# A change to a kernel

A Trainium2 kernel in raw Bass. Each change is traced through the code before it is run; then its result is given, and at the end why.

## The inputs

From the reference program:

~~~python
kernel_name = 'mk_gps_d1_gnn_r8_3eda02'
~~~

The reference program's inputs, by name, type and shape:

~~~text
x: float32 [6250, 256]
src: int32 [200000]
dst: int32 [200000]
L0_gnn_W: float32 [256, 256]
L0_gnn_att_src: float32 [8, 32]
L0_gnn_att_dst: float32 [8, 32]
L0_gnn_bias: float32 [256]
L0_mix_Wqkv: float32 [768, 256]
L0_mix_bqkv: float32 [768]
L0_mix_Wproj: float32 [256, 256]
L0_mix_bproj: float32 [256]
L0_mix_temperature: float32 [1, 8, 1, 1]
L0_ffn_gate_w: float32 [256, 16]
L0_ffn_gate_b: float32 [16]
L0_ffn_w1: float32 [16, 256, 512]
L0_ffn_b1: float32 [16, 512]
L0_ffn_w2: float32 [16, 512, 256]
L0_ffn_b2: float32 [16, 256]
L0_ffn_gamma: float32 [256]
L0_ffn_beta: float32 [256]
~~~

## The kernel

This version passes the check below. Parts that the changes do not touch are left out, as marked.

~~~python
from contextlib import ExitStack
import concourse.bass as bass
from concourse import mybir
F32 = mybir.dt.float32
BF16 = mybir.dt.bfloat16
I32 = mybir.dt.int32
U32 = mybir.dt.uint32
ALU = mybir.AluOpType
ACT = mybir.ActivationFunctionType
AXX = mybir.AxisListType.X
RMAX = bass.bass_isa.ReduceOp.max
P = 128
# ... lines 13 to 16 left out
C = D // H
# ... lines 18 to 21 left out
TILES_PER_CHUNK = 4
CHUNK = TILES_PER_CHUNK * P
CHUNKS = 392
STEPS = CHUNKS + BLOCKS - 1
# ... lines 26 to 47 left out
R = 4
# ... lines 49 to 59 left out
assert CHUNKS * CHUNK >= E and CHUNKS == OCT * (T - 1)
def wait(eng, sem, value):
    if isinstance(value, int) and value <= 0:
        return
    eng.wait_ge(sem, value)
# ... lines 65 to 70 left out
def ring(eng, count, slots, body):
    for j in range(slots):
        body(j, j)
    with eng.Fori(1, count // slots) as i:
        for j in range(slots):
            body(i * slots + j, j)
def ring_peeled(eng, count, slots, body):
    ring(eng, count - slots, slots, body)
    for j in range(slots):
        body(count - slots + j, j)
def moments(dve, mv, st):
    m, v = mv[:, :, 0], mv[:, :, 1]
    dve.tensor_tensor(m, st[:, :, 1], st[:, :, 4], ALU.subtract)
    dve.tensor_tensor(st[:, :, 0], st[:, :, 2], st[:, :, 5], ALU.add)
    dve.drain()
    dve.tensor_tensor(v, m, m, ALU.mult)
    dve.drain()
    dve.tensor_scalar(v, v, 0.25, None, ALU.mult)
    dve.tensor_tensor(m, st[:, :, 1], st[:, :, 4], ALU.add)
    dve.drain()
    dve.scalar_tensor_tensor(out=v, in0=st[:, :, 0], scalar=1.0 / D, in1=v, op0=ALU.mult, op1=ALU.add)
    dve.tensor_scalar(m, m, 0.5, None, ALU.mult)
    dve.drain()
def bcast_rows(ap, n):
    return ap.unsqueeze(0).broadcast_to([P, n])
def gps_layer(nc, x, src, dst, gnn_W, att_src, att_dst, gnn_bias, Wqkv, bqkv, Wproj, bproj, temperature,
              gate_w, gate_b, w1, b1, w2, b2, gamma, beta, out):
    top = ExitStack()
    def sb(name, shape, dt=F32, ctx=None):
        return (ctx or top).enter_context(nc.sbuf_tensor(name, shape, dt))
    def ps(name, shape, ctx):
        return ctx.enter_context(nc.psum_tensor(name, shape, F32))
    def sem(name, ctx=None):
        return (ctx or top).enter_context(nc.semaphore(name))
    with top:
        node_rows = nc.dram_tensor("node_rows", (T * P, ROW), F32).ap()
        qn_dram = nc.dram_tensor("qn_dram", (TQ * P, D), F32).ap()
        src_pad = nc.dram_tensor("src_pad", (CHUNKS, CHUNK), I32).ap()
        dst_pad = nc.dram_tensor("dst_pad", (CHUNKS, CHUNK), I32).ap()
        dst_bc = nc.dram_tensor("dst_bc", (4 * P, CHUNK), BF16).ap()
        slot_x = nc.dram_tensor("slot_x", ((SPARE + 1) * SLOT_ROWS, D), F32).ap()
        slot_y = nc.dram_tensor("slot_y", (SLOT_TILES * SLOT_ROWS, D), F32).ap()
        b1_cols = nc.dram_tensor("b1_cols", (NEXP, P, FF // P), F32).ap()
        resid = sb("resid", [P, T, D])
# ... lines 115 to 120 stand in the diff
        ident_bf = sb("ident_bf", [P, P], BF16)
        adm_parts = sb("adm_parts", [P, T, 3, 2 * H], BF16)
        b_gnn = sb("b_gnn", [P, D])
        acc = sb("acc", [P, T, ROW])
        early = ExitStack()
        wp_t = sb("wp_t", [P, 2, D], ctx=early)
        b_proj = sb("b_proj", [P, D], ctx=early)
        mix_w = sb("mix_w", [P, FCH, H, C], ctx=early)
        w_far = sb("w_far", [P, 2, P], ctx=early)
        w_lin = sb("w_lin", [P, 2, P], ctx=early)
        w_gram = sb("w_gram", [P, 2, P], ctx=early)
        k_col = sb("k_col", [P, 2], ctx=early)
        v_col = sb("v_col", [P, 2], ctx=early)
        c_col = sb("c_col", [P, 1], ctx=early)
        sel_sum = sb("sel_sum", [P, FEAT], ctx=early)
        sel_far = sb("sel_far", [P, P], ctx=early)
        head_ones = sb("head_ones", [P, P], ctx=early)
        W_Q = D + 2 * H
        HT = FEAT // 2
        GK = HT + 1
# ... lines 141 to 150 stand in the diff
        b_qkv = sb("b_qkv", [P, 3 * D], ctx=setup)
        ss_scale = sb("ss_scale", [P, 2 * H], ctx=setup)
        nrm_scale = sb("nrm_scale", [P, 2 * H], ctx=setup)
        mv = sb("mv", [P, T, 2], ctx=setup)
        rstd = sb("rstd", [P, T], ctx=setup)
        nmr = sb("nmr", [P, T], ctx=setup)
        a_s = sb("a_s", [P, T, H], ctx=setup)
        meet = sb("meet", [P, FCH + 1, C], ctx=setup)
        tg_sb = [sb(f"tg_sb{i}", [P, GK + P + 1], ctx=setup) for i in range(2)]
        with ExitStack() as c:
            raw = sb("raw", [P, 6, D], ctx=c)
            raw_w = sb("raw_w", [P, 2, D], ctx=c)
            raw_p = sb("raw_p", [P, 2, D], ctx=c)
            gw_t = sb("gw_t", [P, 2, D], ctx=c)
            att_bd = sb("att_bd", [P, 2, 2 * H], ctx=c)
            zrow = sb("zrow", [P, D], ctx=c)
            temp_b = sb("temp_b", [P, H], ctx=c)
            pad_i = sb("pad_i", [P, CHUNK], I32, ctx=c)
            pad_s = sb("pad_s", [P, CHUNK], I32, ctx=c)
            iota_i = sb("iota_i", [P, P], I32, ctx=c)
            iota_ci = sb("iota_ci", [P, 1], I32, ctx=c)
            b1_raw = sb("b1_raw", [NEXP * FF // P, P], ctx=c)
            b1_t = sb("b1_t", [P, NEXP * FF // P], ctx=c)
            st6 = sb("st6", [P, T, 6], ctx=c)
            once = sb("once", [P, 2 * C], ctx=c)
            p_meet = ps("s1_pmeet", [P, 512], c)
            pt = [ps(f"s1_pt{i}", [P, 512], c) for i in range(2)]
            pw = ps("s1_pw", [P, 512], c)
            x_zeroed = sem("x_zeroed", c)
            x_in = [sem(f"x_in{i}", c) for i in range(4)]
            x_rest_in = sem("x_rest_in", c)
            w_in = sem("w_in", c)
            b_in = sem("b_in", c)
            att_zeroed = sem("att_zeroed", c)
            att_in = sem("att_in", c)
            pads_set = sem("pads_set", c)
            scratch_out = sem("scratch_out", c)
            ident_ready = sem("ident_ready", c)
            turned = sem("turned", c)
            copied = sem("copied", c)
            b1_out = sem("b1_out", c)
            watt_ready = sem("watt_ready", c)
            iotas = sem("iotas", c)
            var_ready = sem("var_ready", c)
# ... lines 195 to 207 left out
            def _(sp):
# ... lines 209 to 222 left out
                    for k, a in enumerate((att_src, att_dst)):
                        sp.dma_start(att_bd[p0:p0 + C, h // 4, k * H + h:k * H + h + 1],
                                     a[h:h + 1, :].rearrange("a c -> c a")).then_inc(att_in, 16)
                sp.wait_ge(pads_set, 3)
                full = E // CHUNK
                rest = E - full * CHUNK
                for lst, pad, pads in ((src, src_pad, pad_s), (dst, dst_pad, pad_i)):
                    sp.dma_start(pad[0:full, :], lst[0:full * CHUNK].rearrange("(a b) -> a b", b=CHUNK)).then_inc(scratch_out, 16)
                    sp.dma_start(pad[full:full + 1, 0:rest], lst[full * CHUNK:E].unsqueeze(0)).then_inc(scratch_out, 16)
                    sp.dma_start(pad[full:full + 1, rest:CHUNK], pads[0:1, 0:CHUNK - rest]).then_inc(scratch_out, 16)
                    sp.dma_start(pad[full + 1:CHUNKS, :], pads[0:CHUNKS - full - 1, :]).then_inc(scratch_out, 16)
                sp.dma_start(slot_x[SPARE * SLOT_ROWS:(SPARE + 1) * SLOT_ROWS, :].rearrange("(t p) f -> p t f", p=P),
                             zrow[:].unsqueeze(1).broadcast_to([P, SLOT_ROWS // P, D])).then_inc(scratch_out, 16)
                for t in range(T, TQ):
                    sp.dma_start(qn_dram[t * P:(t + 1) * P, :], zrow[:]).then_inc(scratch_out, 16)
                sp.wait_ge(scratch_out, (9 + TQ - T) * 16)
                sp.wait_ge(copied, len(turns) + 1)
                sp.dma_start(b1_cols.rearrange("e p c -> p e c"), b1_t[:].rearrange("p (e c) -> p e c", e=NEXP)).then_inc(b1_out, 16)
                sp.wait_ge(b1_out, 16)
            @block.gpsimd
            def _(pool):
                pool.memset(ident[:], 0.0)
                pool.memset(ones[:], 1.0)
                pool.memset(valid[:], 1.0)
                pool.iota(iota_i[:], [[1, P]], base=0, channel_multiplier=0)
                pool.iota(iota_ci[:], [[1, 1]], base=0, channel_multiplier=1).then_inc(iotas, 1)
                pool.drain()
                pool.affine_select(out=ident[:], in_=ident[:], compare_op=ALU.not_equal, fill=1.0, base=0,
                                   pattern=[[-1, P]], channel_multiplier=1).then_inc(ident_ready, 1)
                pool.affine_select(out=valid[:], in_=valid[:], compare_op=ALU.is_ge, fill=0.0, base=N - 1,
                                   pattern=[[-P, T]], channel_multiplier=-1)
                for ap, vec, n in ((b_qkv, bqkv, 3 * D), (b_proj, bproj, D), (b_gnn, gnn_bias, D)):
                    pool.dma_start(ap[:], bcast_rows(vec, n)).then_inc(b_in, 16)
                pool.dma_start(temp_b[:], bcast_rows(temperature.rearrange("a h b c -> (a h b c)"), H)).then_inc(b_in, 16)
            @block.vector
            def _(dve):
                dve.memset(resid[:, NFULL:T, :], 0.0).then_inc(x_zeroed, 1)
                dve.memset(att_bd[:], 0.0).then_inc(att_zeroed, 1)
                dve.memset(pad_s[:], 0).then_inc(pads_set, 1)
                dve.memset(pad_i[:], PAD_DST).then_inc(pads_set, 1)
                dve.memset(zrow[:], 0.0).then_inc(pads_set, 1)
                dve.memset(ss_scale[:, 0:H], SCALE * SCALE)
                dve.memset(ss_scale[:, H:2 * H], 1.0)
                dve.memset(nrm_scale[:, H:2 * H], SCALE)
                dve.wait_ge(iotas, 1)
# ... lines 268 to 273 stand in the diff
                    dve.tensor_reduce(once[:, half * C:(half + 1) * C], ident[:].rearrange("p (j i) -> p i j", i=C), AXX, ALU.add)
                dve.memset(head_ones[:], 0.0)
                dve.memset(c_col[:], SCALE ** 4 * C_COEF)
                dve.drain()
                for j in range(HALF):
                    dve.memset(head_ones[j * C:(j + 1) * C, j * C:(j + 1) * C], 1.0)
                base = once[:, 0:1]
                dve.tensor_tensor(sel_sum[:].rearrange("p (d i) -> p d i", i=C), once[:, 0:C].unsqueeze(1).broadcast_to([P, DIAGS - 1, C]),
                                  bass.AP(base.tensor, base.offset, [[base.ap[0][0], P], [1, DIAGS - 1], [1, C]]), ALU.add).then_inc(sel_built, 1)
                id4 = ident[:].rearrange("p (j a b) -> p j a b", j=HALF, a=2)
                far4 = sel_far[:].rearrange("p (j a b) -> p j a b", j=HALF, a=2)
                for a in range(2):
                    dve.tensor_tensor(far4[:, :, a, :], id4[:, :, 0, :], id4[:, :, 1, :], ALU.add)
                dve.tensor_tensor(meet[:, FCH, :], once[:, 0:C], once[:, DIAGS - 1:DIAGS - 1 + C], ALU.add)
                for t in range(T):
                    if t % (NFULL // 4) == 0 and t < NFULL:
                        dve.wait_ge(x_in[t // (NFULL // 4)], 16)
                    if t == NFULL:
                        dve.wait_ge(x_rest_in, 16)
                    dve.bn_stats(st6[:, t, :], resid[:, t, :])
                dve.drain()
                moments(dve, mv, st6)
                dve.tensor_scalar(rstd[:], mv[:, :, 1], LN_EPS, None, ALU.add).then_inc(var_ready, 1)
                dve.wait_ge(std_ready, 1)
                dve.reciprocal(rstd[:], rstd[:])
                dve.drain()
                dve.scalar_tensor_tensor(out=nmr[:], in0=mv[:, :, 0], scalar=-1.0, in1=rstd[:], op0=ALU.mult, op1=ALU.mult)
                dve.wait_ge(b_in, 4 * 16)
                dve.tensor_scalar(nrm_scale[:, 0:H], temp_b[:], SCALE * SCALE, None, ALU.mult)
                dve.wait_ge(meet_turned, 1)
                dve.tensor_copy(meet[:, 0:FCH, :], p_meet[:, 0:FCH * C].rearrange("p (m i) -> p m i", i=C))
                dve.drain()
                dve.tensor_scalar(meet[0:C, 0, :], meet[0:C, 0, :], -0.5, None, ALU.mult)
            @block.tensor
            def _(pe):
                pe.wait_ge(ident_ready, 1)
                pe.wait_ge(sel_built, 1)
                for m in range(FCH):
                    mm = pe.transpose(p_meet[:, m * C:(m + 1) * C], sel_sum[0:C, m * P:(m + 1) * P], ident[0:C, 0:C])
                mm.then_inc(meet_turned, 1)
                pe.wait_ge(w_in, 5 * 16)
                for n, (a, _) in enumerate(turns):
                    if n >= 2:
                        pe.wait_ge(copied, n - 1)
                    pe.transpose(pt[n % 2][:, 0:P], a, ident[:]).then_inc(turned, 1)
# ... lines 319 to 346 left out
        with ExitStack() as c:
# ... lines 348 to 375 left out
            ones_set = sem("ones_set", c)
# ... lines 377 to 399 left out
            def _(act):
                def normalise(t, s):
                    act.activation(xn[s][:], resid[:, bass.ds(t, 1), :].rearrange("p a f -> p (a f)"), ACT.Identity,
                                   bias=nmr[:, bass.ds(t, 1)], scale=rstd[:, bass.ds(t, 1)]).then_inc(xn_ready, 1)
                def take_xt(t, s):
                    act.wait_ge(xt_in_psum, t + 1)
                    wait(act, projected, t - 1)
                    act.copy(xt[s][:], p_t[:, 0:D].rearrange("p (a b) -> p a b", a=2)).then_inc(xt_ready, 1)
                def body(t, s):
                    act.wait_ge(projected, t + 1)
                    wait(act, row_out[s], (t - s) * 8)
# ... lines 411 to 414 left out
                    act.activation(sq[:], qk[s][:], ACT.Square).then_inc(squared, 1)
# ... lines 416 to 421 left out
                    wait(act, summed, t - 1)
                    act.activation(vm[s][:], v[s][:], ACT.Copy, scale=mask[s][:])
                    act.wait_ge(k_ready, t + 1)
                    act.activation(km[s][:].rearrange("p (h e) -> p h e", h=H), kk[s][:, :, 0:C], ACT.Copy,
                                   scale=mask[s][:]).then_inc(masked, 1)
# ... lines 427 to 437 left out
            def _(pe):
# ... lines 439 to 443 left out
                def turn(t, s):
                    pe.wait_ge(xn_ready, t + 1)
                    wait(pe, xt_ready, t)
# ... lines 447 to 458 left out
                def body(t, s):
                    pe.wait_ge(xt_ready, t + 1)
                    wait(pe, row_ready, t)
                    wait(pe, qkv_taken, t)
# ... lines 463 to 489 left out
            def _(dve):
# ... lines 491 to 502 left out
                def body(t, s):
                    first = isinstance(t, int) and t == 0
                    dve.wait_ge(projected, t + 1)
                    wait(dve, masked, t - 1)
                    wait(dve, pool_feats, t - 1)
# ... lines 508 to 510 left out
                    if not first:
                        wait(dve, summed, t - 2)
# ... lines 513 to 531 left out
                    wait(dve, summed, t - 1)
# ... lines 533 to 556 left out
            def _(pool):
                def body(t, s):
                    pool.wait_ge(k_ready, t + 1)
                    wait(pool, q_out[s], (t - s) * 8)
                    pool.tensor_tensor(qst[s][:].rearrange("p (h e) -> p h e", h=H), qk[s][:, 0:D].rearrange("p (h e) -> p h e", h=H),
                                       inv[s][:, 0:H].unsqueeze(2).broadcast_to([P, H, C]), ALU.mult).then_inc(q_ready, 1)
                    wait(pool, summed, t - 1)
# ... lines 564 to 581 left out
        with ExitStack() as c:
            fd = sb("fd", [1, CHUNKS], I32, ctx=c)
            fdf = sb("fdf", [1, CHUNKS], ctx=c)
            ci = sb("ci", [1, CHUNKS], I32, ctx=c)
            cf = sb("cf", [1, CHUNKS], ctx=c)
            scol = sb("scol", [P, G4], ctx=c)
            cmp = sb("cmp", [P, G4, CHUNKS], ctx=c)
# ... lines 589 to 591 left out
            cidx = sb("cidx", [P, G4], I32, ctx=c)
            needcol = sb("needcol", [P, G4], ctx=c)
            d_rows = [sb(f"d_rows{i}", [P, CHUNK], I32, ctx=c) for i in range(G4)]
# ... lines 595 to 608 left out
            b_turned = sem("b_turned", c)
            rows_in = [sem(f"rows_in{i}", c) for i in range(G4)]
            rows_ready = sem("rows_ready", c)
            rows_turned = sem("rows_turned", c)
            lists_ready = sem("lists_ready", c)
            rows_taken = sem("rows_taken", c)
            dst_out = sem("dst_out", c)
            gmax_part = sem("gmax_part", c)
            gmax_ready = sem("gmax_ready", c)
            block = c.enter_context(nc.Block())
            @block.sync
            def _(sp):
                sp.dma_start(fd[:], dst_pad[:, 0:1].rearrange("c a -> a c"), allow_slow_non_contiguous=True).then_inc(first_in, 16)
                for g in range(G4):
                    sp.wait_ge(rows_taken, g + 1)
                    sp.dma_start(dst_bc[g * P:(g + 1) * P, :], d_bf[g][:]).then_inc(dst_out, 16)
                sp.wait_ge(dst_out, G4 * 16)
            @block.gpsimd
            def _(pool):
                pool.iota(ci[:], [[1, CHUNKS]], base=0, channel_multiplier=0).then_inc(chunk_nr, 1)
                pool.wait_ge(gmax_part, 1)
                pool.partition_all_reduce(gmax_all[:], gmax[:], P, RMAX).then_inc(gmax_ready, 1)
                pool.wait_ge(b_ready, 1)
                for g in range(G4):
                    pool.indirect_dma_start(d_rows[g][:], None, dst_pad, bass.IndirectOffsetOnAxis(ap=cidx[:, g:g + 1], axis=0)).then_inc(rows_in[g], 16)
            @block.vector
            def _(dve):
                dve.tensor_reduce(gmax[:], a_s[:].rearrange("p t h -> p h t"), AXX, ALU.max).then_inc(gmax_part, 1)
                dve.wait_ge(first_in, 16)
                dve.wait_ge(chunk_nr, 1)
                dve.tensor_scalar(fd[:], fd[:], P.bit_length() - 1, None, ALU.arith_shift_right)
                dve.tensor_copy(cf[:], ci[:])
                for g in range(G4):
                    dve.tensor_scalar(scol[:, g:g + 1], iota_col[:], float(g * P), None, ALU.add)
                dve.drain()
                dve.tensor_copy(fdf[:], fd[:])
                dve.drain()
                dve.tensor_tensor(fdf[:], fdf[:], cf[:], ALU.add).then_inc(g_ready, 1)
                dve.wait_ge(g_spread, 1)
                for g in range(G4):
                    dve.tensor_scalar(cmp[:, g, 1:CHUNKS], p_g[:, 1:CHUNKS], scol[:, g:g + 1], None, ALU.is_le)
                dve.drain()
                dve.tensor_reduce(ccol[:], cmp[:, :, 1:CHUNKS], AXX, ALU.add)
                dve.drain()
# ... lines 653 to 659 stand in the diff
                dve.tensor_tensor(shift[:], adm[:, :, 0:H], gmax_all[:].unsqueeze(1).broadcast_to([P, T, H]), ALU.add)
                dve.memset(acc[:], 0.0)
                dve.drain()
                dve.scalar_tensor_tensor(out=adm[:, :, H:2 * H], in0=shift[:], scalar=SLOPE, in1=shift[:], op0=ALU.mult, op1=ALU.max)
                dve.drain()
                for part in range(3):
                    dve.tensor_copy(adm_parts[:, :, part, :], adm[:])
                    dve.drain()
                    if part < 2:
                        dve.tensor_tensor(adm[:], adm[:], adm_parts[:, :, part, :], ALU.subtract)
                        dve.drain()
                dve.wait_ge(b_turned, 1)
                dve.tensor_scalar(blk_row, p_b[0:1, :], float(T - 1), None, ALU.min)
                dve.tensor_copy(need_row, p_need[C:C + 1, :])
                for g in range(G4):
                    dve.wait_ge(rows_in[g], 16)
                    wait(dve, rows_turned, g)
                    dve.drain()
                    dve.tensor_copy(d_f[:], d_rows[g][:])
                    dve.drain()
                    dve.tensor_scalar(d_f[:], d_f[:], b128[:, g:g + 1], float(P), ALU.subtract, ALU.min).then_inc(rows_ready, 1)
                    dve.drain()
                    dve.tensor_scalar(d_bf[g][:].rearrange("c (u p) -> c u p", u=TILES_PER_CHUNK),
                                      d_f[:].rearrange("c (p u) -> c u p", u=TILES_PER_CHUNK), -1.0, None, ALU.max).then_inc(rows_taken, 1)
                    dve.wait_ge(rows_turned, g + 1)
                    dve.tensor_scalar(dst_t[:, g * P:(g + 1) * P, :].rearrange("p s u -> p u s"), p_d[:].rearrange("p (u s) -> p u s", u=4),
                                      -1.0, None, ALU.max).then_inc(lists_ready, 1)
            @block.tensor
            def _(pe):
                pe.wait_ge(g_ready, 1)
                pe.matmul(p_g[:, 0:CHUNKS], ones[0:1, :], fdf[:], start=True, stop=True).then_inc(g_spread, 1)
                pe.wait_ge(b_ready, 1)
                for g in range(G4):
                    for bank, at, col in ((p_b, 0, bcol), (p_need, C, needcol)):
                        mm = pe.matmul(bank[at:at + 1, g * P:(g + 1) * P], col[:, g:g + 1], ident[:], start=True, stop=True)
                mm.then_inc(b_turned, 1)
                for g in range(G4):
                    pe.wait_ge(rows_ready, g + 1)
                    wait(pe, lists_ready, g)
                    d3 = d_f[:].rearrange("c (p u) -> c u p", u=TILES_PER_CHUNK)
                    for u in range(TILES_PER_CHUNK):
                        mm = pe.transpose(p_d[:, u * P:(u + 1) * P], d3[:, u, :], ident[:])
                    mm.then_inc(rows_turned, 1)
        setup.close()
        TC = TILES_PER_CHUNK
        with ExitStack() as c:
# ... lines 706 to 711 stand in the diff
            lg = [sb(f"lg{i}", [P, TC, H], ctx=c) for i in range(2)]
            qs = sb("qs", [P, GT4, D], ctx=c)
            q_t = [sb(f"q_t{i}", [P, GW], ctx=c) for i in range(2)]
            q_gram = [sb(f"q_gram{i}", [P, GW], ctx=c) for i in range(2)]
            r_norm = [sb(f"r_norm{i}", [P, GW], ctx=c) for i in range(2)]
            feat = [sb(f"qfeat{i}", [P, GW], ctx=c) for i in range(FR)]
            y_t = [sb(f"y_t{i}", [P, GW], ctx=c) for i in range(2)]
            p_m = [ps(f"p_m{i}", [P, 512], c) for i in range(2)]
            p_scr = [ps(f"p_scr{i}", [P, GW], c) for i in range(SCR)]
            p_y = ps("p_y", [P, GW], c)
            p_sp = [ps(f"p_sp{i}", [P, 512], c) for i in range(2)]
            q_in = sem("q_in", c)
            act_filled = sem("act_filled", c)
            act_freed = sem("act_freed", c)
            dve_filled = sem("dve_filled", c)
            dve_freed = sem("dve_freed", c)
            feat_used = sem("feat_used", c)
            y_summed = sem("y_summed", c)
            y_scaled = sem("y_scaled", c)
            idx_in = [sem(f"idx_in{i}", c) for i in range(R)]
            chunks_in = sem("chunks_in", c)
            gather_opened = sem("gather_opened", c)
            gathered = [sem(f"gathered{i}", c) for i in range(R)]
            sel_ready = sem("sel_ready", c)
            dst_in = [sem(f"dst_in{i}", c) for i in range(R)]
            sel_t_ready = sem("sel_t_ready", c)
            dst_spread = sem("dst_spread", c)
            logit_ready = sem("logit_ready", c)
            weight_ready = sem("weight_ready", c)
            msg_ready = sem("msg_ready", c)
            msg_summed = sem("msg_summed", c)
            acc_added = sem("acc_added", c)
            block = c.enter_context(nc.Block())
            def rounds(eng, body):
                for k in range(SPAN):
                    body(k, k, 0, None)
                with eng.Fori(1, GROUPS_Q) as i:
                    for k in range(SPAN):
                        body(i * SPAN + k, k, i, i - 1)
                for k in range(OCT):
                    body(GROUPS_Q * SPAN + k, k, None, GROUPS_Q - 1)
                with eng.Fori(GROUPS_Q * SPAN // OCT + 1, STEPS // OCT) as i:
                    for k in range(OCT):
                        body(i * OCT + k, k, None, None)
# ... lines 756 to 765 left out
            def bank_free(pe, n, name):
# ... lines 767 to 769 left out
                if old in by_act:
                    wait(pe, act_freed, act_count(n - back, old))
                else:
                    wait(pe, dve_freed, dve_count(n - back, old))
            def slot(name):
                return squared.index(name) % FR
            def slot_free(act, n, name):
                f = squared.index(name)
                old, back = (f - FR, 0) if f >= FR else (max(range(f, NF, FR)), 1)
                wait(act, feat_used, (n - back) * NF + (old + 1))
            def p_e(j):
                return p_sp[j % 2][:, 0:TC * 2 * H]
            def chunk_in(ch, j):
                return (ch - j) * (16 * TC // R) + 16 * TC
            @block.gpsimd
            def _(pool):
                def last_use(ch):
                    return pool.value_load(first_row[0:1, bass.ds(ch - (R - 1), 1)], min_val=1, max_val=STEPS)
                def body(ch, j, done):
                    if done is not None:
                        pool.wait_ge(msg_ready, done)
                    pool.wait_ge(idx_in[j], (ch - j) * (16 // R) + 16)
                    pool.sem_inc(gather_opened, 1)
                    for u in range(TC):
                        pool.indirect_dma_start(rows_g[:, j, u, :], None, node_rows,
                                                bass.IndirectOffsetOnAxis(ap=idx[j][:, u:u + 1], axis=0)).then_inc(gathered[j], 16)
                for j in range(R):
                    body(j, j, None)
                with pool.Fori(1, CHUNKS // R) as i:
                    done = [last_use(i * R + j) for j in range(R)]
                    for j in range(R):
                        body(i * R + j, j, done[j])
            @block.sync
            def _(sp):
                def fetch(ch, j):
                    sp.dma_start(idx[j][:], src_pad[bass.ds(ch, 1), :].rearrange("a (p u) -> (a p) u", u=TC)).then_inc(idx_in[j], 16)
                def arrived(ch, j):
                    sp.wait_ge(gathered[j], chunk_in(ch, j))
                    sp.sem_inc(chunks_in, 1)
                for j in range(R):
                    fetch(j, j)
                for j in range(R):
                    arrived(j, j)
                    fetch(R + j, j)
                with sp.Fori(1, CHUNKS // R - 1) as i:
                    for j in range(R):
                        arrived(i * R + j, j)
                        fetch(i * R + R + j, j)
                for j in range(R):
                    arrived(CHUNKS - R + j, j)
            @block.scalar
            def _(act):
                def load(n):
# ... lines 823 to 828 stand in the diff
                def take_norm(n, g):
                    act.wait_ge(act_filled, act_count(n, f"N{g}"))
                    act.activation(r_norm[g][:], bank(f"N{g}")[:], ACT.Identity, bias=c_col[:]).then_inc(act_freed, 1)
                def square(n, name):
                    act.wait_ge(act_filled, act_count(n, name))
                    slot_free(act, n, name)
                    act.activation(feat[slot(name)][:], bank(name)[:], ACT.Square).then_inc(act_freed, 1)
                def square_pairs(n, g, m):
                    for h in range(HALF):
                        square(n, f"P{g}{m}{h}")
                def query(n, k):
                    if k == 0:
                        take_queries(n, 0)
                        take_queries(n, 1)
                        load(n + 1)
                    elif k == 1:
                        square_pairs(n, 0, 0)
                    elif k == 2:
                        square_pairs(n, 0, 1)
                    elif k == 3:
                        take_norm(n, 0)
                    elif k == 4:
                        square_pairs(n, 0, 2)
                        take_norm(n, 1)
                    elif k == 5:
                        square_pairs(n, 0, 3)
                    elif k == 6:
                        square(n, "S0")
                    elif k in (7, 8):
                        square_pairs(n, 1, k - 7)
                    elif k in (10, 11):
                        square_pairs(n, 1, k - 8)
                    elif k == 12:
                        square(n, "S1")
                def body(s, k, n, last):
                    j = k % R
# ... lines 865 to 887 stand in the diff
                    dve.tensor_tensor(sel[j][:], iota_bf[:].unsqueeze(1).broadcast_to([P, TC, P]),
                                      d.unsqueeze(2).broadcast_to([P, TC, P]), ALU.is_equal).then_inc(sel_ready, 1)
                def block_of(s):
                    return dve.value_load(blk_row[0:1, bass.ds(s, 1)], min_val=0, max_val=T - 1)
                def accumulate(s, j, b):
                    a = acc[:, bass.ds(b, 1), :].rearrange("p a f -> p (a f)")
                    dve.wait_ge(msg_summed, s + 1)
                    dve.tensor_tensor(a, a, p_m[j % 2][:, 0:ROW], ALU.add).then_inc(acc_added, 1)
                def add_mix(n, t2):
                    dve.wait_ge(dve_filled, dve_count(n, f"O{t2}"))
                    r = resid[:, bass.ds(n * GT4 + 2 * t2, 2), :]
                    dve.tensor_tensor(r, r, bank(f"O{t2}")[:].rearrange("p (t f) -> p t f", t=2), ALU.add).then_inc(dve_freed, 1)
                    dve.drain()
                    dve.tensor_tensor(r, r, b_proj[:].unsqueeze(1).broadcast_to([P, 2, D]), ALU.add)
                def times_gram(n, g):
                    dve.wait_ge(dve_filled, dve_count(n, f"G{g}"))
                    dve.scalar_tensor_tensor(out=q_gram[g][:], in0=bank(f"G{g}")[:], scalar=k_col[:, g:g + 1], in1=q_t[g][:],
                                             op0=ALU.add, op1=ALU.mult).then_inc(dve_freed, 1)
                def invert_norm(n, g):
                    dve.wait_ge(act_freed, act_count(n, f"N{g}"))
                    dve.reciprocal(r_norm[g][:], r_norm[g][:])
                def scale_y(n, g):
                    dve.wait_ge(y_summed, n * 2 + (g + 1))
                    dve.scalar_tensor_tensor(out=y_t[g][:], in0=p_y[:], scalar=v_col[:, g:g + 1], in1=r_norm[g][:],
                                             op0=ALU.add, op1=ALU.mult).then_inc(y_scaled, 1)
                def query(k, n, last):
                    if last is not None and k == 0:
                        add_mix(last, 0)
                        if not (isinstance(last, int) and last == GROUPS_Q - 1):
                            add_mix(last, 1)
                    if n is None:
                        return
                    if k == 2:
                        times_gram(n, 0)
                    elif k == 3:
                        times_gram(n, 1)
                    elif k == 4:
                        invert_norm(n, 0)
                    elif k == 5:
                        invert_norm(n, 1)
                    elif k == 9:
                        scale_y(n, 0)
                    elif k == 14:
                        scale_y(n, 1)
                def body(s, k, n, last):
                    j = k % R
                    if not (isinstance(s, int) and s < 2):
                        b = block_of(s - 2)
                    need = dve.value_load(need_row[0:1, bass.ds(s, 1)], min_val=1, max_val=CHUNKS)
                    slot = (need - 1) & (R - 1)
                    j1 = (j + 1) % R
                    select(s + 1, j1)
                    dve.wait_ge(chunks_in, need)
                    dve.wait_ge(dst_spread, s + 1)
                    g3 = rows_g[:, bass.ds(slot, 1), :, :].rearrange("p a u f -> p (a u) f")
                    pe3 = p_e(j).rearrange("p (u a) -> p u a", u=TC)
                    l = lg[j % 2]
                    dve.tensor_tensor(l[:], g3[:, :, D:ROW], pe3[:, :, 0:H], ALU.add)
                    dve.drain()
                    dve.scalar_tensor_tensor(out=l[:], in0=l[:], scalar=SLOPE, in1=l[:], op0=ALU.mult, op1=ALU.max)
                    dve.drain()
                    dve.tensor_tensor(l[:], l[:], pe3[:, :, H:2 * H], ALU.subtract).then_inc(logit_ready, 1)
                    if not (isinstance(s, int) and s < 2):
                        accumulate(s - 2, j - 2, b)
                    query(k, n, last)
# ... lines 953 to 961 stand in the diff
                for s in (STEPS - 2, STEPS - 1):
                    dve.drain()
                    accumulate(s, s % R, block_of(s))
                dve.drain()
            @block.tensor
            def _(pe):
                def block_of(s):
                    return pe.value_load(blk_row[0:1, bass.ds(s, 1)], min_val=0, max_val=T - 1)
                def spread(s, j, b):
                    wait(pe, logit_ready, s - 1)
                    pe.wait_ge(sel_t_ready, s + 1)
                    for u in range(TC):
                        for part in range(3):
                            mm = pe.matmul(p_e(j)[:, u * 2 * H:(u + 1) * 2 * H], sel_t[j][:, u * P:(u + 1) * P],
                                           adm_parts[:, bass.ds(b, 1), part, :].rearrange("p a f -> p (a f)"), start=(part == 0), stop=(part == 2))
                    mm.then_inc(dst_spread, 1)
                def aggregate(s, j):
                    wait(pe, acc_added, s - 1)
                    pe.wait_ge(msg_ready, s + 1)
                    pe.wait_ge(sel_ready, s + 1)
                    for u in range(TC):
                        mm = pe.matmul(p_m[j % 2][:, 0:ROW], sel[j][:, u, :], msg[j % 2][:, u, :], start=(u == 0), stop=(u == TC - 1))
                    mm.then_inc(msg_summed, 1)
                def turn_queries(n, g):
                    if g == 0:
                        pe.wait_ge(q_in, n * 16 + 16)
                    bank_free(pe, n, f"T{g}")
                    for t in range(GT4):
                        mm = pe.transpose(bank(f"T{g}")[:, t * P:(t + 1) * P], qs[:, t, g * P:(g + 1) * P], ident[:])
                    mm.then_inc(act_filled, 1)
                def sum_pairs(n, g, m):
                    pe.wait_ge(act_freed, act_count(n, f"T{g}"))
                    for h in range(HALF):
                        name = f"P{g}{m}{h}"
                        rows = slice(h * C, (h + 1) * C)
                        bank_free(pe, n, name)
                        pe.matmul(bank(name)[:], sel_sum[rows, m * P:(m + 1) * P], q_t[g][rows, :], start=True, stop=True).then_inc(act_filled, 1)
                def weigh(n, g, m):
                    if m == 0:
                        wait(pe, y_scaled, n * 2 + g)
                    for h in range(HALF):
                        name = f"P{g}{m}{h}"
                        pe.wait_ge(act_freed, act_count(n, name))
                        pe.matmul(p_y[h * C:(h + 1) * C, :], mix_w[:, m, g * HALF + h, :], feat[slot(name)][:], start=(m == 0), stop=False,
# ... lines 1006 to 1085 left out
        early.close()
# ... lines 1087 to 1090 left out
        places = sb("places", [P, 2, T], I32, ctx=late)
        y_places = sb("y_places", [P, 2, T], I32, ctx=late)
        exp_row = sb("exp_row", [1, P], I32, ctx=late)
        tile_row = sb("tile_row", [1, P], I32, ctx=late)
        g_b = sb("g_b", [P, D], ctx=late)
        be_b = sb("be_b", [P, D], ctx=late)
        with ExitStack() as c:
# ... lines 1098 to 1120 left out
            offs_i = sb("offs_i", [1, NEXP], I32, ctx=c)
            ti = sb("ti", [P, NEXP], I32, ctx=c)
# ... lines 1123 to 1172 left out
            def _(dve):
                def scale(ph):
# ... lines 1175 to 1177 left out
                def residual(ph):
# ... lines 1179 to 1185 left out
                    if ph + AHEAD < PHASES:
                        scale(ph + AHEAD)
# ... lines 1188 to 1203 left out
                for ph in range(AHEAD):
                    scale(ph)
# ... lines 1206 to 1212 left out
                def choose(ph):
# ... lines 1214 to 1227 left out
                    for k in range(2):
                        dve.tensor_tensor(oh[k][:, span, :], idf[:, span, k:k + 1].broadcast_to([P, TP, NEXP]),
                                          iota_row[:, 0:NEXP].unsqueeze(1).broadcast_to([P, TP, NEXP]), ALU.is_equal)
# ... lines 1231 to 1287 left out
                dve.tensor_tensor(used[:], ends[:, NEXP - 1:NEXP], iota_col[:], ALU.is_gt)
                dve.drain()
                dve.tensor_scalar(ecmp[:], base[:], iota_col[:], None, ALU.is_le)
# ... lines 1291 to 1298 left out
                dve.scalar_tensor_tensor(out=begin[:], in0=begin[:], scalar=float(SPARE), in1=iota_col[:], op0=ALU.subtract, op1=ALU.add)
# ... lines 1300 to 1325 left out
            def _(act):
                def body(u, s):
                    act.wait_ge(x_turned, u + 1)
                    wait(act, logits, u - 1)
# ... lines 1330 to 1339 left out
            def _(pe):
                def turn(u, s):
                    pe.wait_ge(xl_ready, 2 * u + 2)
                    wait(pe, xt_ready, u - 1)
# ... lines 1344 to 1347 left out
                def gate(u, s):
                    pe.wait_ge(xt_ready, u + 1)
                    if u % (TP // 2) == 0:
                        wait(pe, logits_taken, u // (TP // 2) - 1)
# ... lines 1352 to 1358 left out
                def rank(ph):
                    pe.wait_ge(tri_ready, 1)
                    pe.wait_ge(cnt_ready, ph + 1)
                    wait(pe, places_ready, ph - 1)
                    c2 = cnt[:].rearrange("p t e -> p (t e)")
                    pe.matmul(p_r[ph % 2][:, 0:PC], tri[:], c2, start=True, stop=True)
                    pe.matmul(p_r[ph % 2][:, PC:2 * PC], ones[:], c2, start=True, stop=True).then_inc(ranked, 1)
# ... lines 1366 to 1380 left out
            def _(pool):
                pool.affine_select(out=tri[:], in_=ones[:], compare_op=ALU.is_ge, fill=0.0, base=-1,
                                   pattern=[[1, P]], channel_multiplier=-1).then_inc(tri_ready, 1)
                def bias(ph):
# ... lines 1385 to 1388 left out
                for ph in range(AHEAD):
                    bias(ph)
                for ph in range(PHASES):
                    if ph + AHEAD < PHASES:
                        bias(ph + AHEAD)
# ... lines 1394 to 1400 left out
        with ExitStack() as c:
# ... lines 1402 to 1427 left out
            def _(sp):
                def body(t, s):
                    e = sp.value_load(exp_row[0:1, bass.ds(t, 1)], min_val=0, max_val=NEXP - 1)
                    q = sp.value_load(tile_row[0:1, bass.ds(t, 1)], min_val=0, max_val=SPARE)
                    wait(sp, x_turned, t - WR + 1)
                    sp.dma_start(xs[s][:], slot_x[bass.ts(q, SLOT_ROWS), :].rearrange("(p a) f -> p a f", a=HALVES)).then_inc(x_in[s], 16)
                    wait(sp, y_ready, t - WR + 1)
# ... lines 1435 to 1442 left out
            def _(pe):
                def turn(t, s):
                    pe.wait_ge(x_in[s], (t - s) * (16 // WR) + 16)
                    wait(pe, xt_ready, t)
# ... lines 1447 to 1451 left out
                def first(t, s):
                    pe.wait_ge(w_in[s], w_loaded(t, s))
                    pe.wait_ge(xt_ready, t + 1)
                    wait(pe, ht_ready, t - 1)
# ... lines 1456 to 1460 left out
                def second(t, s):
                    pe.wait_ge(ht_ready, t + 1)
                    wait(pe, y_ready, t - 1)
# ... lines 1464 to 1478 left out
            def _(act):
                def body(t, s):
                    act.wait_ge(hidden, t + 1)
                    act.wait_ge(w_in[s], w_loaded(t, s))
                    wait(act, y_in_psum, t - 1)
                    for m in range(KF):
                        a = act.activation(ht[s % 2][:, m, :], p_h[s % 2][:, m * SLOT_ROWS:(m + 1) * SLOT_ROWS], ACT.Relu, bias=ba[s][:, m:m + 1])
# ... lines 1486 to 1488 left out
            def _(dve):
                def turned(t, s):
                    dve.wait_ge(x_turned, t + 1)
                    wait(dve, hidden, t - 1)
                    dve.tensor_copy(xst[s % 2][:].rearrange("p k r -> p (k r)"), p_x[:]).then_inc(xt_ready, 1)
                def body(t, s):
# ... lines 1495 to 1498 left out
                    wait(dve, y_out[s % 2], (t - s % 2) * 8)
# ... lines 1500 to 1512 left out
        with ExitStack() as c:
# ... lines 1514 to 1528 left out
            def _(pool):
                for t in range(BLOCKS):
                    wait(pool, ya_used, t - YR + 1)
# ... lines 1532 to 1606 left out
~~~

## The check

Each version is built for the chip and then run in the instruction-level simulator with its race detector on. The run must end, and the outputs must be finite and agree with the reference within bounds. A version can fail by a data race, a semaphore race, a deadlock, NaN or inf, wrong values, a read of memory that it has not written, or a refusal by the build. The simulator fills memory that was never written with NaN and refuses most reads of bytes that still belong to an earlier tile.

## Change 1, to the kernel above

~~~diff
--- before.py
+++ after.py
@@ -115,6 +115,7 @@
         ident = sb("ident", [P, P])
         iota_row = sb("iota_row", [P, P])
         iota_col = sb("iota_col", [P, 1])
+        iota_neg = sb("iota_neg", [P, 1])
         ones = sb("ones", [P, P])
         valid = sb("valid", [P, T])
         iota_bf = sb("iota_bf", [P, P], BF16)
@@ -141,10 +142,10 @@
         G4 = 4
         SP_ = G4 * P
         dst_t = sb("dst_t", [P, SP_, TILES_PER_CHUNK], BF16, ctx=early)
-        tables = sb("tables", [C + 1, SP_], I32, ctx=early)
+        tables = sb("tables", [2 * C + 1, SP_], I32, ctx=early)
         blk_row = tables[0:1, :]
         need_row = tables[C:C + 1, :]
-        first_row = sb("first_row", [1, CHUNKS], I32, ctx=early)
+        first_row = tables[2 * C:2 * C + 1, 0:CHUNKS]
         setup = ExitStack()
         adm = sb("adm", [P, T, 2 * H], ctx=setup)
         w_cat = sb("w_cat", [P, 2, 2 * D + 2 * D + 2 * H], ctx=setup)
@@ -268,6 +269,7 @@
                 dve.tensor_copy(iota_row[:], iota_i[:])
                 dve.tensor_copy(iota_bf[:], iota_i[:])
                 dve.tensor_copy(iota_col[:], iota_ci[:])
+                dve.tensor_scalar(iota_neg[:], iota_ci[:], -1.0, None, ALU.mult)
                 dve.wait_ge(ident_ready, 1)
                 dve.tensor_copy(ident_bf[:], ident[:])
                 for half in range(2):
@@ -653,7 +655,7 @@
                 dve.tensor_copy(cidx[:], ccol[:])
                 dve.tensor_tensor(bcol[:], scol[:], ccol[:], ALU.subtract)
                 dve.tensor_scalar(needcol[:], ccol[:], 1.0, None, ALU.add)
-                dve.tensor_copy(first_row[:], fdf[:])
+                dve.tensor_copy(first_row, fdf[:])
                 dve.drain()
                 dve.tensor_scalar(b128[:], bcol[:], float(P), None, ALU.mult).then_inc(b_ready, 1)
                 dve.wait_ge(gmax_ready, 1)
@@ -706,6 +708,7 @@
             idx = [sb(f"idx{i}", [P, TC], I32, ctx=c) for i in range(R)]
             rows_g = sb("rows_g", [P, R, TC, ROW], ctx=c)
             msg = [sb(f"msg{i}", [P, TC, ROW], ctx=c) for i in range(2)]
+            apart = [sb(f"apart{i}", [P, TC * P], BF16, ctx=c) for i in range(2)]
             dst_all = [sb(f"dst_all{i}", [P, TC * P], BF16, ctx=c) for i in range(R)]
             sel = [sb(f"sel{i}", [P, TC, P], ctx=c) for i in range(R)]
             sel_t = [sb(f"sel_t{i}", [P, TC * P], BF16, ctx=c) for i in range(R)]
@@ -823,6 +826,12 @@
                     act.dma_start(qs[:], qn_dram[bass.ts(n, GW), :].rearrange("(t p) f -> p t f", p=P)).then_inc(q_in, 16)
                 def load_dst(s, j):
                     act.dma_start(dst_all[j][:], dst_bc[bass.ds(s, 1), :].broadcast_to([P, TC * P])).then_inc(dst_in[j], 16)
+                def select_turned(s, j):
+                    act.wait_ge(dst_in[j], (s - j) * (16 // R) + 16)
+                    act.activation(apart[j % 2][:], dst_all[j][:], ACT.Square, bias=iota_neg[:])
+                    act.drain()
+                    wait(act, dst_spread, s - R + 1)
+                    act.activation(sel_t[j][:], apart[j % 2][:], ACT.Relu, bias=ones[:, 0:1], scale=-1.0).then_inc(sel_t_ready, 1)
                 def take_queries(n, g):
                     act.wait_ge(act_filled, act_count(n, f"T{g}"))
                     act.copy(q_t[g][:], bank(f"T{g}")[:]).then_inc(act_freed, 1)
@@ -865,23 +874,21 @@
                     wait(act, msg_summed, s - 1)
                     act.wait_ge(logit_ready, s + 1)
                     act.activation(msg[j % 2][:, :, D:ROW], lg[j % 2][:], ACT.Exp).then_inc(weight_ready, 1)
-                    act.wait_ge(sel_t_ready, s + 1)
                     load_dst(s + R, j)
+                    select_turned(s + 3, (j + 3) % R)
                     if n is not None:
                         query(n, k)
                 load(0)
                 for j in range(R):
                     load_dst(j, j)
+                for j in range(3):
+                    select_turned(j, j)
                 rounds(act, body)
                 for j in range(R):
                     act.wait_ge(dst_in[j], (STEPS // R + 1) * 16)
                 act.wait_ge(q_in, (GROUPS_Q + 1) * 16)
             @block.vector
             def _(dve):
-                def select_turned(s, j):
-                    dve.wait_ge(dst_in[j], (s - j) * (16 // R) + 16)
-                    wait(dve, dst_spread, s - R + 1)
-                    dve.tensor_scalar(sel_t[j][:], dst_all[j][:], iota_col[:], None, ALU.is_equal).then_inc(sel_t_ready, 1)
                 def select(s, j):
                     wait(dve, msg_summed, s - R + 1)
                     d = dst_t[:, bass.ds(s, 1), :].rearrange("p s u -> p (s u)")
@@ -953,9 +960,6 @@
                     dve.wait_ge(weight_ready, s + 1)
                     m4 = msg[j % 2][:, :, 0:D].rearrange("p u (h e) -> p u h e", h=H)
                     dve.tensor_tensor(m4, g3[:, :, 0:D].rearrange("p u (h e) -> p u h e", h=H), msg[j % 2][:, :, D:ROW].unsqueeze(3).broadcast_to([P, TC, H, C]), ALU.mult).then_inc(msg_ready, 1)
-                    select_turned(s + 3, (j + 3) % R)
-                for j in range(3):
-                    select_turned(j, j)
                 select(0, 0)
                 rounds(dve, body)
                 dve.wait_ge(dst_spread, STEPS + 2)
~~~

### Trace

1. Diff, in order.
 - `iota_neg` [P,1] F32 is added in the top scope.
 - `tables` grows from C+1 to 2C+1 rows. `first_row` becomes row 2C, columns 0:CHUNKS, in place of its own tensor.
 - DVE writes `iota_neg` from `iota_ci` in setup.
 - The copy into `first_row` drops its `[:]`.
 - `apart`, two [P,512] BF16 buffers, is added to the main scope.
 - `select_turned` is now defined on ACT: Square into `apart[j % 2]`, drain, Relu into `sel_t[j]`, `sel_t_ready` +1.
 - The ACT body loses `act.wait_ge(sel_t_ready, s + 1)` and gains `select_turned(s + 3, (j + 3) % R)`. ACT also gets a prologue of three calls.
 - DVE loses the definition, the per-step call and the prologue.

2. Space. `tables` costs 512*4 = 2048 bytes per partition before and after. The separate `first_row` returned 392*4 = 1568 bytes, `apart` takes 2*1024 = 2048, and `iota_neg` takes 4 plus padding. Net growth in the main phase is about half a KiB. The total cannot be formed because FR, SCR, GW and other tensors are partly in lines left out.

3. `iota_neg`: who writes it, and is it legal? `dve.tensor_scalar(iota_neg[:], iota_ci[:], -1.0, None, ALU.mult)` follows `dve.wait_ge(iotas, 1)`. That increment sits on the Pool iota which writes `iota_ci`. Values are 0..-127, exact in fp32. ACT reads it several blocks later, after setup's block has ended, as `iota_col` is read by DVE. `ones[:, 0:1]` comes from the setup memset on Pool. Both are [P,1] fp32 SBUF operands, which ACTIVATE takes as bias.

4. `first_row` in `tables`. `h // 4` and the four `HALF` blocks of C rows in 128 partitions give C = 32, so row 2C is partition 64 and the tensor has 65 rows. CHUNKS = 392 fits in 512 columns. The copy reads `fdf` on partition 0 and writes partition 64. Both are quadrant starts, and the Vector engine page of the Trainium skill treats input and output start quadrants separately, with a differing one only holding the instruction. Source and output are one partition each.
 Does another write hit row 64? `blk_row` writes row 0 and `need_row` row 32, so no. Pool's `first_row[0:1, bass.ds(ch - (R - 1), 1)]` keeps its indices: ch from 4 to 391 gives columns 1 to 388. All were written in the previous block. The RAW on `fdf` is covered by the drains between its last add and the copy. This relocation holds.

5. Values of `sel_t`. `dst_all` holds integers clamped to -1..128, all exact in bf16. Square gives (d-p)^2. For d = p it is 0. For |d-p| = 1 it is exactly 1. The largest is (−1−127)^2 = 128^2 = 16384, and rounding to bf16 cannot bring a value of 1 or more below 1. Relu(1 - apart) is 1 for 0 and 0 for every value of at least 1. d = -1 or 128 never matches p in 0..127. That equals the removed `is_equal`. The affine step is one fused operation, exact here. An error near 1 in Square or Relu would leak only a tiny weight; the ScalarE page gives both functions a 1 ULP budget, and the bf16 output absorbs that.

6. RAW and WAR on `apart`. Square writes `apart[s % 2]`, `act.drain()` follows, and Relu reads it. For the next use of slot 0: call 0 has Relu(0); call 1 has Square(1), drain, Relu(1); call 2 has Square(2), writing slot 0. The drain in call 1 stands between Relu(0) and Square(2). In the loop (j+3)%4 keeps the parity of s+3: s=0 gives buffer 1, s=1 gives buffer 0, s=2 gives 1. Alternation continues from call 2's buffer 0.

7. The removed wait guarded `dst_all[j]` before `load_dst(s + R, j)`. Is the DMA now free to overtake Square(s)? Issue order alone would not do. Square(s) ran at ACT step s-3 and was followed by a drain. A semaphore chain also exists: Relu(s) raises `sel_t_ready` to s+1; PE's `pe.wait_ge(sel_t_ready, s + 1)` precedes the spread that raises `dst_spread` to s+1; DVE waits for that before `logit_ready` s+1; and ACT waits `logit_ready` s+1 directly above the load. For s=0: `sel_t_ready` 1, `dst_spread` 1, `logit_ready` 1, then load 4 into slot 0. Closed by `act.wait_ge(logit_ready, s + 1)`.

8. `dst_in` counts. Call s waits (s-j)*4+16. For s=3, j=3: 16, the prologue load. For s=4, j=0: 32, the second load of slot 0, issued at step 0; the call comes at step 1. For s=STEPS+2 the load was issued at step STEPS-2 and the call is at STEPS-1. Can load s+4 help meet the wait for load s? It is issued at step s, three steps after that wait on the same engine, so each semaphore has one DMA in flight. The final `(STEPS // R + 1) * 16` still counts the loads.

9. `sel_t` reuse. Relu(s) waits `dst_spread` ≥ s-3, which is the completion of spread s-4, the last reader of that slot. At body step 0 (call 3) the value is 0 and skipped, slot 3 being unused. At step 1 (call 4) it waits 1, satisfied because step 1 already saw `logit_ready` 2. `sel_t_ready` has a single incrementer, in order, as before.

10. Can a cycle appear? The PE body is left out, but the final `dst_spread` of STEPS+2 is consistent with spreading s+2 at step s. That needs `sel_t_ready` s+3, given by ACT at step s-1 before its `query`. ACT step s-1 needs `logit_ready` s, hence `dst_spread` s and `sel_t_ready` s, from step s-4. In the prologue calls 0,1,2 depend only on their DMAs, so spreads 0, 1 and 2 have their masks. ACT's query at step s waits for PE work of about step s, and PE's spread before it needs only ACT step s-1. Since the select precedes the query inside a step, a blocked query withholds no mask that PE needs there. No cycle appears in the printed lines.

11. DVE neighbours after the removal. The removed `tensor_scalar` and its waits were not the only spacing. `accumulate` on the same `acc` block in successive steps has the two drains of the logit code between, and `dve.wait_ge(dst_spread, s + 1)` is still in the body. The `msg` product raises `msg_ready` itself. In the tail, `dve.drain()` stands before each accumulate. Nothing depended on the removed instruction.

12. End of block. The last Relu (index STEPS+2, slot 2) has no waiter before the tensors are freed. ACT has no closing drain; only DMA waits follow. An earlier block hands data over the same boundary without a semaphore: Pool's `valid`. The block exit therefore has to complete engine work, though its implementation is not printed. A small residual risk remains.

13. Weighing. No fault was found. The riskiest new access is the DMA rewrite of `dst_all[j]` without the old wait, closed by the drain and by `act.wait_ge(logit_ready, s + 1)`. Residual risks are the unprinted space total with half a KiB of growth, the unseen PE order and the block exit. The forecast is that the version passes.

Verdict before the run: it passes the check (chance of passing: 88 in 100).

### Result

The version passed the check. It also gave the right result on a Trainium2 chip.

## Why change 1 passed

A near version failed with a data race:

~~~text
RaceCondition: Single-core race (core 0)
READ(apart) without proper synchronization with prior op WRITE(apart) which is Activation instruction #483, but this READ is only synchronized with Activation instructions through #477.
Prior Instruction I-1506 : ACT Activation wait:S[dst_in0]>=16 out=[dt.bfloat16@apart_set:[[512, 128], [1, 512]]] in=[dt.bfloat16@dst_all0_set:[[512, 128], [1, 512]], dt.float32@iota_neg_set:[[1, 128], [1, 1]], 1, 0] func=ActivationFunctionType.Square 
[cut]
~~~

From that version to this one:

~~~diff
--- before.py
+++ after.py
@@ -709,5 +709,5 @@
             rows_g = sb("rows_g", [P, R, TC, ROW], ctx=c)
             msg = [sb(f"msg{i}", [P, TC, ROW], ctx=c) for i in range(2)]
-            apart = sb("apart", [P, TC * P], BF16, ctx=c)
+            apart = [sb(f"apart{i}", [P, TC * P], BF16, ctx=c) for i in range(2)]
             dst_all = [sb(f"dst_all{i}", [P, TC * P], BF16, ctx=c) for i in range(R)]
             sel = [sb(f"sel{i}", [P, TC, P], ctx=c) for i in range(R)]
@@ -829,7 +829,8 @@
                 def select_turned(s, j):
                     act.wait_ge(dst_in[j], (s - j) * (16 // R) + 16)
-                    act.activation(apart[:], dst_all[j][:], ACT.Square, bias=iota_neg[:])
+                    act.activation(apart[j % 2][:], dst_all[j][:], ACT.Square, bias=iota_neg[:])
+                    act.drain()
                     wait(act, dst_spread, s - R + 1)
-                    act.activation(sel_t[j][:], apart[:], ACT.Relu, bias=ones[:, 0:1], scale=-1.0).then_inc(sel_t_ready, 1)
+                    act.activation(sel_t[j][:], apart[j % 2][:], ACT.Relu, bias=ones[:, 0:1], scale=-1.0).then_inc(sel_t_ready, 1)
                 def take_queries(n, g):
                     act.wait_ge(act_filled, act_count(n, f"T{g}"))
~~~

The riskiest place is the new pair on ACT: Square writes `apart[j % 2]` and Relu reads the same bytes. FIFO issue does not show that Square's output has landed. `act.drain()` between them closes this.

The near version lacked that line. Its message names the pair directly: READ(apart) is synchronised only through Activation #477, while the WRITE is #483, printed as the `Square` with `wait:S[dst_in0]>=16`. The intervening `wait(act, dst_spread, s - R + 1)` is skipped for early `s` and never waits on Square.

The two buffers serve the opposite direction. Relu(0) reads buffer 0, Square(1) writes buffer 1, the drain follows, and only then does Square(2) rewrite buffer 0. One buffer with the drain was not run. It would likely leave Square(1) unordered after Relu(0) in the prologue.

The removed `act.wait_ge(sel_t_ready, s + 1)` is replaced for `dst_all[j]` by that drain and by the chain Relu, spread, `logit_ready`, ending in `act.wait_ge(logit_ready, s + 1)` before `load_dst`.

The rule that a same-engine dependency between two ACT compute instructions needs a completion point comes from the message. The Trainium skill's VectorE page supports it with a measured stale ScalarE accumulator output used as the next op's `scale`; it does not measure this tensor-to-tensor pair.

The trace in hindsight. The forecast was right, and step 6 decided it: it found the drain between Square and Relu, and the alternation that keeps Square(2) behind Relu(0). Step 7 closed the removed wait. Step 7 and step 10 lean on PE's body order, which is left out; step 12 guesses at the block exit; step 2 could not form the space total. The build and run settle the space, the absence of a deadlock and the exit of this block in the simulator, and the chip run gave the right result. Step 13 ranked the `dst_all[j]` rewrite as the riskiest access, while the near version failed on `apart`, which step 6 had already closed.

To carry over. When a one-instruction computation is split into two on ACT with a scratch tile, check for a drain or a completion wait between write and read, and then for what orders the next write of that scratch after the last read.
